# A change to a kernel

A Trainium2 kernel in Tile for eight cores. Each change is traced through the code before it is run; then its result is given, and at the end why.

## The inputs

From the reference program:

~~~python
kernel_name = 'mk_adaln_d2_jaxref_r4_4881b5'
~~~

The reference program's inputs, by name, type and shape, before any split over the cores:

~~~text
L0_attn_query: bfloat16 [4, 1024, 256]
L0_attn_Wq: bfloat16 [256, 256]
L0_attn_bq: bfloat16 [256]
L0_attn_Wk: bfloat16 [256, 256]
L0_attn_bk: bfloat16 [256]
L0_attn_Wv: bfloat16 [256, 256]
L0_attn_bv: bfloat16 [256]
L0_attn_Wo: bfloat16 [256, 256]
L0_attn_bo: bfloat16 [256]
L0_attn_conv_w: bfloat16 [16, 16, 3]
L0_attn_conv_b: bfloat16 [16]
L0_ffn_W_fc: bfloat16 [1024, 256]
L0_ffn_W_proj: bfloat16 [256, 1024]
L0_c: bfloat16 [4, 256]
L0_wmod: bfloat16 [256, 1536]
L1_attn_Wq: bfloat16 [256, 256]
L1_attn_bq: bfloat16 [256]
L1_attn_Wk: bfloat16 [256, 256]
L1_attn_bk: bfloat16 [256]
L1_attn_Wv: bfloat16 [256, 256]
L1_attn_bv: bfloat16 [256]
L1_attn_Wu: bfloat16 [256, 256]
L1_attn_bu: bfloat16 [256]
L1_attn_Wo: bfloat16 [256, 256]
L1_attn_bo: bfloat16 [256]
L1_attn_scale: bfloat16 [256]
L1_ffn_Wg: bfloat16 [256, 8]
L1_ffn_W1: bfloat16 [8, 256, 512]
L1_ffn_W2: bfloat16 [8, 256, 512]
L1_ffn_W3: bfloat16 [8, 512, 256]
L1_c: bfloat16 [4, 256]
L1_wmod: bfloat16 [256, 1536]
~~~

## The kernel

This version passes the check below. Parts that the changes do not touch are left out, as marked.

~~~python
import numpy as np
from concourse import mybir
import concourse.bass as bass
from concourse.masks import make_identity
F32 = mybir.dt.float32
F16 = mybir.dt.float16
BF = mybir.dt.bfloat16
FR = mybir.dt.float32r
A = mybir.ActivationFunctionType
O = mybir.AluOpType
AX = mybir.AxisListType.X
THETA = None
# ... lines 13 to 19 left out
def _thresholds():
    th = []
    for j in range(1, 6):
        lo, hi = 0.0, 4.0
        for _ in range(80):
            mid = 0.5 * (lo + hi)
            if _spike_count(mid) >= j:
                hi = mid
            else:
                lo = mid
        th.append(lo)
    return th
def input_shard_spec():
    b = ("core_a", "core_b")
    return {
# ... lines 35 to 42 stand in the diff
    nc = tc.nc
    out = outs[0]
    pe, act, dve, pool, sp = nc.tensor, nc.scalar, nc.vector, nc.gpsimd, nc.sync
    pid = nc.partition_id()
    hf = pid % 2
    table = np.zeros((8, 4), np.float32)
    for r in range(8):
        table[r] = [r % 2, 1 - r % 2, -(1 - r % 2), 0]
    flag_dram = nc.inline_tensor(table, name="flag_table")
    with (
        tc.sbuf_pool(name="const", bufs=1) as cp,
        tc.sbuf_pool(name="main", bufs=1) as mp,
        tc.sbuf_pool(name="work", bufs=2) as wp,
    ):
        _body(tc, nc, ins, outs[0], pid, hf, flag_dram, cp, mp, wp)
def _body(tc, nc, ins, out, pid, hf, flag_dram, cp, mp, wp):
    pe, act, dve, pool, sp = nc.tensor, nc.scalar, nc.vector, nc.gpsimd, nc.sync
    x_in = ins["L0_attn_query"]
    orecv = cp.tile([128, 8, 512], BF, name="orecv")
    srecv = cp.tile([128, 8, 256], BF, name="srecv")
    yrecv = [cp.tile([128, 8, 512], BF, name="yrecv%d" % i) for i in range(2)]
    kcm = tc.sbuf_pool(name="attk", bufs=1)
    kp = kcm.__enter__()
    scm = tc.sbuf_pool(name="stage0", bufs=1)
    s0 = scm.__enter__()
    xt = mp.tile([128, 8, 256], BF, name="xt")
    sp.dma_start(out=xt[:, 0:4, :], in_=x_in[0, bass.ds(hf * 512, 512), :].rearrange("(j p) e -> p j e", p=128))
    sp.dma_start(out=xt[:, 4:8, :], in_=x_in[0, bass.ds(512 - hf * 512, 512), :].rearrange("(j p) e -> p j e", p=128))
    def load(name, shape, src, eng=sp, dtype=BF, pool_=cp):
        t = pool_.tile(shape, dtype, name=name)
        eng.dma_start(out=t[:], in_=src)
        return t
    def stash(dst, src, eng=sp):
        eng.dma_start(out=dst, in_=src)
# ... lines 77 to 105 stand in the diff
    bvu1 = cp.tile([1, 512], BF, name="bvu1")
    sp.dma_start(out=bvu1[:, 0:256], in_=ins["L1_attn_bv"][:].rearrange("(a p) -> a p", a=1))
    sp.dma_start(out=bvu1[:, 256:512], in_=ins["L1_attn_bu"][:].rearrange("(a p) -> a p", a=1))
    bo1 = load("bo1", [1, 256], ins["L1_attn_bo"][:].rearrange("(a p) -> a p", a=1))
# ... lines 110 to 135 stand in the diff
    bmask = cp.tile([128, 4, 32], F32, name="bmask")
    pool.memset(bmask[:], 1.0)
    pool.affine_select(out=bmask[:], in_=bmask[:], pattern=[[-32, 4], [0, 32]], compare_op=O.is_ge, fill=0.0, base=0, channel_multiplier=1)
    pool.affine_select(out=bmask[:], in_=bmask[:], pattern=[[32, 4], [0, 32]], compare_op=O.is_ge, fill=0.0, base=31, channel_multiplier=-1)
    def rstd_of(var_ap, n, tag):
        v = wp.tile([128, 8], F32, name="rv_" + tag, tag="rv")
        r = wp.tile([128, 8], F32, name="rr_" + tag, tag="rr", bufs=4)
        pool.tensor_scalar(v[:, :n], var_ap, 1e-5, 1.0, op0=O.add, op1=O.mult)
        pool.tensor_tensor(r[:, :n], v[:, :n], phalf[:, :n], op=O.pow)
        return r
    def stats(src, mv):
# ... lines 147 to 354 stand in the diff
            for m in range(2):
                for n in range(2):
# ... lines 357 to 363 stand in the diff
            for kb in range(8):
                pe.transpose(ps[:, kb * 128 : kb * 128 + 128], P[i][:, kb * 128 : kb * 128 + 128], id16[:])
            PT[i] = ap.tile([128, 1024], F16, name="PT", tag="PT")
            if i % 2:
                dve.tensor_copy(PT[i][:], ps[:])
            else:
                act.activation(PT[i][:], ps[:], A.Copy)
# ... lines 371 to 401 stand in the diff
    x2 = mp.tile([128, 4, 256], F32, name="x2")
    x3 = mp.tile([128, 4, 256], F32, name="x3")
    theta = _thresholds()
    def norm_T(pp, x, cols, ci, dst, tag):
        for j in range(4):
            m_ = wp.tile([128, 2], F32, name="mv" + tag, tag="mvn", bufs=4)
            stats(x[:, j, :], m_[:])
            r = rstd_of(m_[:, 1:2], 1, tag + str(j))
            xn_ = wp.tile([128, 256], F16, name="xn" + tag, tag="xnn", bufs=4)
            dve.tensor_scalar(xn_[:], x[:, j, :], m_[:, 0:1], r[:, 0:1], op0=O.subtract, op1=O.mult)
            pt = pp.tile([128, 2, 128], F16, name="ptn" + tag, tag="ptn")
            for k in range(2):
                pe.transpose(pt[:, k, :], xn_[:, k * 128 : k * 128 + 128], id16[:])
            for k in range(2):
                act.activation(dst[:, k, j * 128 : j * 128 + 128], pt[:, k, :], A.Identity, scale=cols[:, ci + 2 + k : ci + 3 + k], bias=cols[:, ci + k : ci + k + 1])
    with tc.psum_pool(name="ps2", bufs=2) as pp:
        orot = mp.tile([128, 512], F16, name="orot")
        peer = orecv[:].rearrange("p (b h) f -> p b h f", h=2)
        dve.tensor_copy(orot[:].bitcast(BF), peer[:, bass.ds(pid // 2, 1), bass.ds(1 - hf, 1), :].rearrange("p a b f -> p (a b f)"))
        OT = mp.tile([128, 2, 512], F16, name="OT")
        for j in range(4):
# ... lines 423 to 435 stand in the diff
            for k in range(2):
                pe.matmul(ph[:], lhsT=wfcT[:, k, f * 128 : f * 128 + 128], rhs=h2[:, k, :], start=k == 0, stop=k == 1)
            rl = wp.tile([128, 512], F16, name="rl", tag="rl", bufs=3)
            act.activation(rl[:], ph[:], A.Relu)
            dve.tensor_tensor(hid[:, f, :], rl[:], rl[:], op=O.mult)
        gb5 = cp.tile([128, 256], F32, name="gb5")
        dve.tensor_scalar(gb5[:], gate0[:, 256:512], 0.2, None, op0=O.mult)
        for j in range(4):
            py = pp.tile([128, 256], F32, name="py", tag="px")
            for f in range(8):
                pe.matmul(py[:], lhsT=hid[:, f, j * 128 : j * 128 + 128], rhs=wpjT[:, f, :], start=f == 0, stop=f == 7)
            cnt = wp.tile([128, 256], BF, name="cnt", tag="cnt")
            dve.tensor_scalar(cnt[:], py[:], theta[0], None, op0=O.is_gt)
            for t in theta[1:]:
                dve.scalar_tensor_tensor(cnt[:], py[:], t, cnt[:], op0=O.is_gt, op1=O.add)
# ... lines 451 to 463 stand in the diff
        dve.tensor_copy(bqf[:, 2:4], bk1[:])
        dve.tensor_scalar(bqm[:], bqf[:], -1.0, None, op0=O.add)
        h3 = mp.tile([128, 2, 512], F16, name="h3")
        norm_T(pp, x2, cols1, 0, h3, "b")
    fcm.__exit__(None, None, None)
    l1cm = tc.sbuf_pool(name="l1", bufs=2, reuse_waits="tile")
    wp = l1cm.__enter__()
    q1 = wp.tile([128, 2, 512], F16, name="q1", bufs=1)
    k1 = wp.tile([128, 2, 512], F16, name="k1", bufs=1)
# ... lines 473 to 476 left out
        tc.psum_pool(name="psA", bufs=1) as pE,
        tc.psum_pool(name="psB", bufs=2) as pp,
        tc.psum_pool(name="psC", bufs=1) as pS,
    ):
        for i, (w, dst) in enumerate(((l1T["Wk"], k1), (l1T["Wq"], q1))):
            bi = 2 if i == 0 else 0
            for m in range(2):
                ps = pp.tile([128, 512], F32, name="pqk", tag="b")
# ... lines 485 to 491 left out
        for j in range(4):
            ps = pp.tile([128, 512], F32, name="pvu", tag="b")
# ... lines 494 to 497 left out
        for j in range(4):
            pt = pp.tile([128, 2, 128], F16, name="ptk", tag="b")
# ... lines 500 to 508 left out
        cc.remote_dma_broadcast_einops(srecv[:], St[:, 3].rearrange("p m f -> p (m f)"), remote_sem=cc.sems[1], repeat="R p f -> S p R f")
        cc.wait_inc(cc.sems[1], 16, acquire=[srecv[:]])
        Rm = wp.tile([128, 2, 128], BF, name="Rm", bufs=1)
        first = srecv[:].rearrange("p (b h) f -> p b h f", h=2)[:, :, 0, :]
# ... lines 513 to 527 left out
        for j in range(4):
# ... lines 529 to 548 left out
            pool.tensor_tensor(rm[:, 0:1], ss[:, 1:2], half[:], op=O.pow)
            dve.tensor_scalar(rm[:, 0:1], rm[:, 0:1], 1e-8, None, op0=O.add)
            dve.reciprocal(rm[:, 1:2], rm[:, 0:1])
            dve.scalar_tensor_tensor(z[:, j, :], po[:], rm[:, 1:2], vu[:, j, 256:512], op0=O.mult, op1=O.mult)
        zT = wp.tile([128, 2, 512], F16, name="zT", bufs=1)
        for j in range(4):
            pt = pp.tile([128, 2, 128], F16, name="ptz", tag="b")
            for m in range(2):
                pe.transpose(pt[:, m, :], z[:, j, m * 128 : m * 128 + 128], id16[:])
# ... lines 558 to 565 stand in the diff
    h4 = mp.tile([128, 2, 512], F16, name="h4")
    acc = mp.tile([128, 4, 256], F32, name="acc")
    with (
        tc.psum_pool(name="psH", bufs=2) as pH,
        tc.psum_pool(name="psY", bufs=2) as pY,
        tc.psum_pool(name="psG", bufs=1) as pG,
    ):
        norm_T(pG, x3, cols1, 4, h4, "c")
# ... lines 574 to 593 left out
        for e in range(8):
            g = wp.tile([128, 4, 512], F16, name="moeg", tag="moeg")
            for f in range(4):
                pa = pH.tile([128, 512], F32, name="pa", tag="pa")
                pb = pH.tile([128, 512], F32, name="pbm", tag="pb")
# ... lines 599 to 614 left out
        for g2 in range(2):
# ... lines 616 to 619 left out
            cc.remote_dma_broadcast_einops(yrecv[g2][:], ys[:, 2 * g2 : 2 * g2 + 2].rearrange("p j e -> p (j e)"), remote_sem=cc.sems[2 + g2], repeat="R p f -> S p R f")
        for g2 in range(2):
            cc.wait_inc(cc.sems[2 + g2], 16, acquire=[yrecv[g2][:]])
            dst = out[:, :, :].rearrange("b (h g j p) e -> g p (b h) j e", h=2, g=2, j=2, p=128)[g2]
            src = yrecv[g2][:].rearrange("p r (j e) -> p r j e", j=2)
# ... lines 625 to 629 left out
~~~

## The check

Each version is built for the chip and then run in the instruction-level simulator with its race detector on. The run must end, and the outputs must be finite and agree with the reference within bounds. A version can fail by a data race, a semaphore race, a deadlock, NaN or inf, wrong values, a read of memory that it has not written, or a refusal by the build. The simulator fills memory that was never written with NaN and refuses most reads of bytes that still belong to an earlier tile. Tile gives a tile its slot at its first write; tiles of one tag take their slots in the order in which the code first writes them, while other ready work may be reordered; a deadlock over slots is found when the kernel is built. The race detector takes semaphore waits and drains, with what follows from them, as order. Queue order serves between TensorE's matmuls and transposes, except in the row-tile case below; on another engine it does not order a compute instruction's write after an earlier compute instruction's read, whatever the distance. It also counts as data races, when nothing orders them, two engines on one PSUM bank and 32-partition quadrant, reads included; two matmuls from different row tiles of one tiling mode into one bank and quadrant; and two Pool instructions in which different Q7 cores both read or both write the same 16 partitions, the cores being counted from each operand's start partition. A wait on an engine's compute instruction covers its earlier compute instructions. Most reads of SBUF or PSUM bytes last written under another tensor's name are refused, padding included.

## Change 1, to the kernel above

~~~diff
--- before.py
+++ after.py
@@ -35,8 +35,6 @@
         "L0_attn_query": (b, None, None),
         "L0_c": (b, None),
         "L1_c": (b, None),
-        "L0_attn_Wv": ("hbm", None),
-        "L0_attn_bv": ("hbm",),
         "L0_attn_conv_w": ("hbm", None, None),
     }
 def kernel(tc, ins, outs):
@@ -77,29 +75,30 @@
         return dst
     def part(t, lo_, a):
         return lambda f: t[:].rearrange("p r f -> p (r f)")[:, lo_ : lo_ + a * f].rearrange("p (a f) -> p a f", a=a)
-    c0 = load("c0", [128, 2], ins["L0_c"][0].rearrange("(a p) -> p a", p=128))
-    wm0 = stash(part(orecv, 0, 2)(1536), ins["L0_wmod"][:, :].rearrange("(a p) f -> p a f", p=128))
+    c0 = load("c0", [128, 2], ins["L0_c"][0].rearrange("(a p) -> p a", p=128), act)
+    wm0a = stash(part(orecv, 0, 2)(512), ins["L0_wmod"][:, 0:512].rearrange("(a p) f -> p a f", p=128), act)
+    wk = load("wk", [128, 2, 256], ins["L0_attn_Wk"][:, :].rearrange("(a p) f -> p a f", p=128), act, pool_=s0)
     wq = load("wq", [128, 2, 256], ins["L0_attn_Wq"][:, :].rearrange("(a p) f -> p a f", p=128), act, pool_=s0)
-    wk = load("wk", [128, 2, 256], ins["L0_attn_Wk"][:, :].rearrange("(a p) f -> p a f", p=128), act, pool_=s0)
-    wv = load("wv", [128, 256], ins["L0_attn_Wv"][:, :], act, pool_=s0)
+    cw = load("cw", [16, 8, 3], ins["L0_attn_conv_w"][:, :, :].rearrange("o h t -> h o t"))
     flg = cp.tile([128, 4], F32, name="flg")
     sp.dma_start(out=flg[:], in_=flag_dram[bass.ds(pid, 1), :].broadcast_to([128, 4]))
-    cw = load("cw", [16, 8, 3], ins["L0_attn_conv_w"][:, :, :].rearrange("o h t -> h o t"))
+    bk0 = load("bk0", [128, 2], ins["L0_attn_bk"][:].rearrange("(a p) -> p a", p=128))
     bq0 = load("bq0", [128, 2], ins["L0_attn_bq"][:].rearrange("(a p) -> p a", p=128))
-    bk0 = load("bk0", [128, 2], ins["L0_attn_bk"][:].rearrange("(a p) -> p a", p=128))
-    bv0 = load("bv0", [1, 128], ins["L0_attn_bv"][:].rearrange("(a p) -> a p", a=1))
+    wv = s0.tile([128, 2, 256], BF, name="wv")
+    bv0 = cp.tile([128, 2], BF, name="bv0")
+    for i in range(2):
+        rows = bass.ds(hf * 128 if i == 0 else 128 - hf * 128, 128)
+        sp.dma_start(out=wv[:, i, :], in_=ins["L0_attn_Wv"][rows, :])
+        sp.dma_start(out=bv0[:, i : i + 1], in_=ins["L0_attn_bv"][rows].rearrange("(p a) -> p a", a=1))
+    wm0b = stash(part(orecv, 1024, 2)(1024), ins["L0_wmod"][:, 512:1536].rearrange("(a p) f -> p a f", p=128))
     bo0 = load("bo0", [1, 256], ins["L0_attn_bo"][:].rearrange("(a p) -> a p", a=1))
-    wo = s0.tile([128, 2, 256], BF, name="wo")
+    wo = cp.tile([128, 2, 256], BF, name="wo")
     wo_src = ins["L0_attn_Wo"]
     sp.dma_start(out=wo[:, :, 0:128], in_=wo_src[:, bass.ds(hf * 128, 128)].rearrange("(a p) f -> p a f", p=128))
     sp.dma_start(out=wo[:, :, 128:256], in_=wo_src[:, bass.ds(128 - hf * 128, 128)].rearrange("(a p) f -> p a f", p=128))
     wfc = stash(part(yrecv[0], 0, 8)(256), ins["L0_ffn_W_fc"][:, :].rearrange("(a p) f -> p a f", p=128))
     wpj = stash(part(yrecv[0], 2048, 2)(1024), ins["L0_ffn_W_proj"][:, :].rearrange("(a p) f -> p a f", p=128))
     c1 = load("c1", [128, 2], ins["L1_c"][0].rearrange("(a p) -> p a", p=128))
-    wm1 = stash(part(yrecv[1], 0, 2)(1536), ins["L1_wmod"][:, :].rearrange("(a p) f -> p a f", p=128))
-    l1w = {}
-    for i, n in enumerate(("Wq", "Wk", "Wv", "Wu", "Wo")):
-        l1w[n] = stash(part(srecv, 512 * i, 2)(256) if i < 4 else part(yrecv[1], 3072, 2)(256), ins["L1_attn_" + n][:, :].rearrange("(a p) f -> p a f", p=128))
     bq1 = load("bq1", [128, 2], ins["L1_attn_bq"][:].rearrange("(a p) -> p a", p=128))
     bk1 = load("bk1", [128, 2], ins["L1_attn_bk"][:].rearrange("(a p) -> p a", p=128))
     sc1 = load("sc1", [128, 2], ins["L1_attn_scale"][:].rearrange("(a p) -> p a", p=128))
@@ -110,26 +109,39 @@
     wg = load("wg", [128, 2, 8], ins["L1_ffn_Wg"][:, :].rearrange("(a p) f -> p a f", p=128))
     mw1 = cp.tile([128, 8, 2, 512], BF, name="mw1")
     mw2 = cp.tile([128, 8, 2, 512], BF, name="mw2")
-    mw3 = cp.tile([128, 8, 4, 256], BF, name="mw3")
     for h in range(2):
         e = slice(4 * h, 4 * h + 4)
         sp.dma_start(out=mw1[:, e], in_=ins["L1_ffn_W1"][e].rearrange("x (a p) f -> p x a f", p=128))
         sp.dma_start(out=mw2[:, e], in_=ins["L1_ffn_W2"][e].rearrange("x (a p) f -> p x a f", p=128))
-        sp.dma_start(out=mw3[:, e], in_=ins["L1_ffn_W3"][e].rearrange("x (a p) f -> p x a f", p=128))
+    QT = kp.tile([128, 2, 1024], FR, name="QT")
+    Kp = kp.tile([128, 2, 2, 514], F32, name="Kp")
+    V = kp.tile([128, 8, 8, 17], F16, name="V")
+    xT = s0.tile([128, 2, 1024], BF, name="xT")
+    rbc = s0.tile([128, 1024], F32, name="rbc")
+    wt = cp.tile([128, 2, 24], F32, name="wt")
+    wfcT = cp.tile([128, 2, 1024], BF, name="wfcT")
+    wpjT = cp.tile([128, 8, 256], BF, name="wpjT")
+    woTg = cp.tile([128, 2, 256], F16, name="woTg")
+    l1T = {n: cp.tile([128, 2, 256], BF, name="l1T" + n) for n in ("Wq", "Wk")}
+    l1vuT = cp.tile([128, 2, 512], BF, name="l1vuT")
+    l1oT = cp.tile([128, 2, 256], F16, name="l1oT")
+    sched = tc.manual_schedule()
+    sched.__enter__()
     id32 = cp.tile([128, 128], F32, name="id32")
+    id16 = cp.tile([128, 128], F16, name="id16")
+    idb = cp.tile([128, 128], BF, name="idb")
     make_identity(nc, id32[:])
-    id16 = cp.tile([128, 128], F16, name="id16")
+    dve.tensor_copy(idb[:], id32[:])
     dve.tensor_copy(id16[:], id32[:])
-    idb = cp.tile([128, 128], BF, name="idb")
-    dve.tensor_copy(idb[:], id32[:])
     phalf = cp.tile([128, 8], F32, name="phalf")
     pool.memset(phalf[:], -0.5)
-    ones_row = cp.tile([1, 128], BF, name="ones_row")
-    pool.memset(ones_row[:], 1.0)
     sel = cp.tile([16, 256], BF, name="sel")
     pool.memset(sel[:], 1.0)
     pool.affine_select(out=sel[:], in_=sel[:], pattern=[[1, 256]], compare_op=O.is_ge, fill=0.0, base=0, channel_multiplier=-16)
     pool.affine_select(out=sel[:], in_=sel[:], pattern=[[-1, 256]], compare_op=O.is_ge, fill=0.0, base=15, channel_multiplier=16)
+    ones_row = cp.tile([1, 128], F16, name="ones_row")
+    pool.memset(ones_row[:], 1.0)
+    pool.memset(V[:], 1.0)
     cmask = cp.tile([128, 128], F32, name="cmask")
     pool.memset(cmask[:], 1.0)
     pool.affine_select(out=cmask[:], in_=cmask[:], pattern=[[1, 128]], compare_op=O.is_ge, fill=0.0, base=0, channel_multiplier=-1)
@@ -147,208 +159,238 @@
         st = wp.tile([128, 6], F32, name="bst", tag="bst", bufs=4)
         dve.bn_stats(st[:], src)
         dve.bn_aggr(mv, st[:])
+    def vcopy(d, s):
+        dve.tensor_copy(d, s)
+    def acopy(d, s):
+        act.activation(d, s, A.Copy)
     def silu_col(c, tag):
         t = cp.tile([128, 2], F32, name="sct" + tag)
         cf = cp.tile([128, 2], F32, name="scf" + tag)
         s = cp.tile([128, 2], F32, name="scs" + tag)
+        s2 = cp.tile([128, 2, 2], F16, name="scp" + tag)
         act.activation(t[:], c[:], A.Tanh, scale=0.5)
         dve.tensor_scalar(cf[:], c[:], 0.5, None, op0=O.mult)
         dve.scalar_tensor_tensor(s[:], t[:], 1.0, cf[:], op0=O.add, op1=O.mult)
-        s16 = cp.tile([128, 2], F16, name="sch" + tag)
-        dve.tensor_copy(s16[:], s[:])
-        return s, s16
-    def modulation(pp, c, wm, tag):
-        s, s16 = silu_col(c, tag)
-        pc = pp.tile([128, 8], F32, name="pc" + tag, tag="small")
-        for i, v in enumerate((0, 1, 3, 4)):
+        dve.tensor_copy(s2[:, 0, :], s[:])
+        dve.tensor_tensor(s2[:, 1, :], s[:], s2[:, 0, :], op=O.subtract)
+        return s2
+    def columns(ps, s2, wsl, vs, tag):
+        n = 2 * len(vs)
+        for i, v in enumerate(vs):
             for hh in range(2):
                 for k in range(2):
-                    pe.matmul(pc[:, 2 * i + hh : 2 * i + hh + 1], lhsT=wm[:, k, v * 256 + hh * 128 : v * 256 + hh * 128 + 128],
-                              rhs=s16[:, k : k + 1], start=k == 0, stop=k == 1)
-        cols = cp.tile([128, 8], F32, name="cols" + tag)
-        dve.tensor_copy(cols[:], pc[:])
-        dve.tensor_scalar(cols[:, 2:4], pc[:, 2:4], 1.0, None, op0=O.add)
-        dve.tensor_scalar(cols[:, 6:8], pc[:, 6:8], 1.0, None, op0=O.add)
-        wgf = s0.tile([128, 2, 512], F32, name="wgf" + tag, tag="wgf", bufs=1)
-        pool.tensor_copy(wgf[:, :, 0:256], wm[:, :, 512:768])
-        pool.tensor_copy(wgf[:, :, 256:512], wm[:, :, 1280:1536])
-        sb = s0.tile([128, 2, 128], F32, name="scb" + tag, tag="scb")
+                    pe.matmul(ps[:, 2 * i + hh : 2 * i + hh + 1], lhsT=wsl(v)[:, k, hh * 128 : hh * 128 + 128],
+                              rhs=s2[:, 0, k : k + 1], start=k == 0, stop=k == 1)
+        cols = cp.tile([128, n], F32, name="cols" + tag)
+        dve.tensor_copy(cols[:], ps[:, 0:n])
+        for i in range(1, len(vs), 2):
+            dve.tensor_scalar(cols[:, 2 * i : 2 * i + 2], ps[:, 2 * i : 2 * i + 2], 1.0, None, op0=O.add)
+        return cols
+    def gates(ps, s2, wsl, tag, scratch):
+        for g_, v in enumerate((2, 5)):
+            i = 0
+            for z_ in range(2):
+                for k in range(2):
+                    pe.matmul(ps[:, g_ * 256 : g_ * 256 + 256], lhsT=s2[:, z_, k : k + 1].to_broadcast([128, 128]), rhs=wsl(v)[:, k, :], start=i == 0, stop=i == 3)
+                    i += 1
+        g = cp.tile([128, 512], F32, name="gate" + tag)
+        ab = scratch.tile([128, 512], F32, name="gab" + tag, tag="gab", bufs=1)
+        act.activation(ab[:], ps[:], A.Abs, scale=2.0)
+        dve.tensor_scalar(g[:], ps[:], 0.0, 0.5, op0=O.is_ge, op1=O.subtract)
+        dve.scalar_tensor_tensor(g[:], ab[:], 0.5, g[:], op0=O.max, op1=O.mult)
+        return g
+    pcm = tc.psum_pool(name="ps0", bufs=2)
+    pp = pcm.__enter__()
+    def transpose_x(n):
+        ps = pp.tile([128, 2, 4, 128], BF, name="trx", tag="trw")
         for k in range(2):
-            dve.tensor_copy(sb[:, k, :], s[:, k : k + 1].to_broadcast([128, 128]))
-        pg = pp.tile([128, 512], F32, name="pg" + tag, tag="small")
-        for k in range(2):
-            pe.matmul(pg[:], lhsT=sb[:, k, :], rhs=wgf[:, k, :], start=k == 0, stop=k == 1)
-        g = cp.tile([128, 512], F32, name="gate" + tag)
-        ab = s0.tile([128, 512], F32, name="gab" + tag, tag="gab", bufs=1)
-        act.activation(ab[:], pg[:], A.Abs, scale=2.0)
-        dve.tensor_scalar(g[:], pg[:], 0.0, 0.5, op0=O.is_ge, op1=O.subtract)
-        dve.scalar_tensor_tensor(g[:], ab[:], 0.5, g[:], op0=O.max, op1=O.mult)
-        return cols, g
-    hi = s0.tile([128, 2, 1024], F16, name="hi")
-    lo = s0.tile([128, 2, 1024], F16, name="lo")
-    QT = kp.tile([128, 2, 1024], FR, name="QT")
-    Kp = kp.tile([128, 2, 2, 514], F32, name="Kp")
-    V = kp.tile([128, 8, 8, 17], F16, name="V")
-    pool.memset(V[:], 1.0)
-    wqT = cp.tile([128, 2, 256], BF, name="wqT")
-    wkT = cp.tile([128, 2, 256], BF, name="wkT")
-    wvT = cp.tile([128, 2, 128], BF, name="wvT")
-    wt = cp.tile([128, 2, 24], F32, name="wt")
-    wfcT = cp.tile([128, 2, 1024], BF, name="wfcT")
-    wpjT = cp.tile([128, 8, 256], BF, name="wpjT")
-    woTg = cp.tile([128, 2, 256], F16, name="woTg")
-    l1T = {n: cp.tile([128, 2, 256], BF, name="l1T" + n) for n in ("Wq", "Wk")}
-    l1vuT = cp.tile([128, 2, 512], BF, name="l1vuT")
-    l1oT = cp.tile([128, 2, 256], F16, name="l1oT")
-    xb = mp.tile([128, 4, 256], F32, name="xb")
-    with tc.psum_pool(name="ps0", bufs=2) as pp:
-        def transw(dsts, blocks, copy):
-            ps = pp.tile([128, 8, 128], BF, name="trw", tag="trw")
-            for i, b in enumerate(blocks):
-                pe.transpose(ps[:, i, :], b, idb[:])
-            for d, sl in dsts:
-                copy(d, ps[:, sl, :])
-        def vcopy(d, s):
-            dve.tensor_copy(d, s)
-        def acopy(d, s):
-            act.activation(d, s, A.Copy)
-        transw([(wkT[:].rearrange("p k (a f) -> p (k a) f", a=2), slice(0, 4)), (wqT[:].rearrange("p k (a f) -> p (k a) f", a=2), slice(4, 8))],
-               [wk[:, a, k * 128 : k * 128 + 128] for k in range(2) for a in range(2)]
-               + [wq[:, a, k * 128 : k * 128 + 128] for k in range(2) for a in range(2)], acopy)
-        transw([(wvT[:], slice(0, 2))], [wv[:, k * 128 : k * 128 + 128] for k in range(2)], acopy)
-        cols0, gate0 = modulation(pp, c0, wm0, "0")
-        pw = pp.tile([128, 2, 24], F32, name="pw", tag="small")
-        for m in range(2):
-            pe.matmul(pw[:, m, :], lhsT=sel[:, m * 128 : m * 128 + 128], rhs=cw[:].rearrange("h o t -> h (o t)"), start=True, stop=True)
-        dve.tensor_copy(wt[:], pw[:])
-        sa16 = cp.tile([128, 2], F16, name="sa16")
-        dve.tensor_copy(sa16[:], cols0[:, 0:2])
-        pb = pp.tile([128, 4], F32, name="pb", tag="small")
-        for i, w in enumerate((wqT, wkT)):
-            for m in range(2):
+            for jj in range(4):
+                pe.transpose(ps[:, k, jj, :], xt[:, 4 * n + jj, k * 128 : k * 128 + 128], idb[:])
+        acopy(xT[:, :, n * 512 : n * 512 + 512], ps[:].rearrange("p k j f -> p k (j f)"))
+    mv = cp.tile([128, 8, 2], F32, name="mv0")
+    r = cp.tile([128, 8], F32, name="r0")
+    r2 = cp.tile([128, 2, 8], F16, name="r2")
+    def x_stats(n):
+        js = slice(4 * n, 4 * n + 4)
+        for j in range(4 * n, 4 * n + 4):
+            stats(xt[:, j, :], mv[:, j, :])
+        pool.tensor_scalar(r[:, js], mv[:, js, 1], 1e-5, 1.0, op0=O.add, op1=O.mult)
+        pool.tensor_tensor(r[:, js], r[:, js], phalf[:, js], op=O.pow)
+    def r_split(n):
+        js = slice(4 * n, 4 * n + 4)
+        dve.tensor_copy(r2[:, 0, js], r[:, js])
+        dve.tensor_tensor(r2[:, 1, js], r[:, js], r2[:, 0, js], op=O.subtract)
+    def r_row(n):
+        pr = pp.tile([128, 512], F32, name="pr", tag="prj")
+        for j in range(4):
+            for z_ in range(2):
+                jj = 4 * n + j
+                pe.matmul(pr[:, j * 128 : j * 128 + 128], lhsT=r2[:, z_, jj : jj + 1].to_broadcast([128, 128]), rhs=id16[:], start=z_ == 0, stop=z_ == 1)
+        acopy(rbc[:, n * 512 : n * 512 + 512], pr[:])
+    rs = cp.tile([128, 2, 3, 2], F32, name="rs")
+    nmean = cp.tile([128, 3, 2], F32, name="nmean")
+    prow = pp.tile([128, 512], F32, name="prow", tag="prow", bufs=1)
+    def shift(i, w, a):
+        junk = s0.tile([128, 256], BF, name="wjunk", tag="wjunk", bufs=2)
+        dve.scalar_tensor_tensor(junk[:], prow[:, 0:256], 1.0, w[:, a, :], op0=O.mult, op1=O.mult, accum_out=rs[:, 1, i, a : a + 1])
+    def scaled(i, w, a):
+        wf = s0.tile([128, 256], F32, name="wf", tag="wf", bufs=4)
+        dve.scalar_tensor_tensor(wf[:], prow[:, 256:512], 1.0, w[:, a, :], op0=O.add, op1=O.mult, accum_out=rs[:, 0, i, a : a + 1])
+        dve.tensor_scalar(nmean[:, i, a : a + 1], rs[:, 0, i, a : a + 1], -1.0 / 256.0, None, op0=O.mult)
+        return wf
+    def part_hi(i, a, wf):
+        h = s0.tile([128, 256], F16, name="wh", tag="wh", bufs=4)
+        act.activation(h[:], wf[:], A.Identity, bias=nmean[:, i, a : a + 1])
+        return h
+    def part_lo(i, a, wf, h):
+        l = s0.tile([128, 256], F16, name="wl", tag="wl", bufs=4)
+        dve.scalar_tensor_tensor(l[:], wf[:], nmean[:, i, a : a + 1], h[:], op0=O.add, op1=O.subtract)
+        return l
+    def weight_parts(i, w):
+        wf = [scaled(i, w, a) for a in range(2)]
+        h = [part_hi(i, a, wf[a]) for a in range(2)]
+        l = [part_lo(i, a, wf[a], h[a]) for a in range(2)]
+        return h, l
+    def weight_T(i, parts):
+        ts = []
+        for z_ in range(2):
+            t = s0.tile([128, 2, 256], F16, name="wT%d%d" % (i, z_))
+            ps = pp.tile([128, 2, 2, 128], F16, name="trq", tag="trw")
+            for a in range(2):
                 for k in range(2):
-                    pe.matmul(pb[:, 2 * i + m : 2 * i + m + 1], lhsT=w[:, k, m * 128 : m * 128 + 128], rhs=sa16[:, k : k + 1], start=k == 0, stop=k == 1)
-        bqk = cp.tile([128, 4], F32, name="bqk")
-        dve.tensor_tensor(bqk[:, 0:2], pb[:, 0:2], bq0[:], op=O.add)
-        dve.tensor_scalar(bqk[:, 0:2], bqk[:, 0:2], 0.25, None, op0=O.mult)
-        dve.tensor_tensor(bqk[:, 2:4], pb[:, 2:4], bk0[:], op=O.add)
-        padc = cp.tile([128, 2, 2], F32, name="padc")
-        dve.tensor_scalar(padc[:, 0, :], bqk[:, 2:4], flg[:, 2:3], None, op0=O.mult)
-        dve.tensor_scalar(padc[:, 1, :], bqk[:, 2:4], flg[:, 0:1], -1.0, op0=O.mult, op1=O.mult)
-        mv = cp.tile([128, 8, 2], F32, name="mv0")
-        for j in range(8):
-            stats(xt[:, j, :], mv[:, j, :])
-        for n in range(2):
-            xn = s0.tile([128, 4, 256], F32, name="xn", tag="xn", bufs=2)
-            r = rstd_of(mv[:, 4 * n : 4 * n + 4, 1], 4, "n%d" % n)
-            for j in range(4):
-                jj = 4 * n + j
-                dve.tensor_scalar(xn[:, j, :], xt[:, jj, :], mv[:, jj, 0:1], r[:, j : j + 1], op0=O.subtract, op1=O.mult)
-            for k in range(2):
-                pt = pp.tile([128, 512], F32, name="ptx", tag="ptx")
-                for j in range(4):
-                    pe.transpose(pt[:, j * 128 : j * 128 + 128], xn[:, j, k * 128 : k * 128 + 128], id32[:])
-                s = slice(n * 512, n * 512 + 512)
-                act.activation(hi[:, k, s], pt[:], A.Copy, scale=cols0[:, 2 + k : 3 + k])
-                dve.scalar_tensor_tensor(lo[:, k, s], pt[:], cols0[:, 2 + k : 3 + k], hi[:, k, s], op0=O.mult, op1=O.subtract)
-        def project(w, m, n):
-            ps = pp.tile([128, 512], F32, name="prj", tag="prj")
-            i = 0
-            for src in (hi, lo):
-                for k in range(2):
-                    pe.matmul(ps[:], lhsT=w[:, k, m * 128 : m * 128 + 128], rhs=src[:, k, n * 512 : n * 512 + 512], start=i == 0, stop=i == 3)
-                    i += 1
-            return ps
-        for m in range(2):
-            for n in range(2):
-                ps = project(wkT, m, n)
-                act.activation(Kp[:, m, n, 1:513], ps[:], A.Copy)
-            for n, col, src, f, c in ((0, 0, (1, 512), 0, 0), (1, 513, (0, 1), 0, 0), (0, 513, (1, 1), 1, 1), (1, 0, (0, 512), 1, 1)):
-                dve.tensor_scalar(Kp[:, m, n, col : col + 1], Kp[:, m, src[0], src[1] : src[1] + 1], flg[:, f : f + 1], padc[:, c, m : m + 1], op0=O.mult, op1=O.add)
-        for n in (1, 0):
-            for m in range(2):
-                ps = project(wqT, m, n)
-                act.activation(QT[:, m, n * 512 : n * 512 + 512], ps[:], A.Identity, scale=0.25, bias=bqk[:, m : m + 1])
-        sab = cp.tile([128, 2, 128], F16, name="sab")
-        for k in range(2):
-            dve.tensor_copy(sab[:, k, :], cols0[:, k : k + 1].to_broadcast([128, 128]))
-        for j in range(8):
-            ps = pp.tile([128, 128], F32, name="prv", tag="prj")
-            for k in range(2):
-                pe.matmul(ps[:], lhsT=hi[:, k, j * 128 : j * 128 + 128], rhs=wvT[:, k, :], start=k == 0, stop=False)
-            for k in range(2):
-                pe.matmul(ps[:], lhsT=sab[:, k, :], rhs=wvT[:, k, :], start=False, stop=False)
-            pe.matmul(ps[:], lhsT=ones_row[:], rhs=bv0[:], start=False, stop=True)
-            act.activation(V[:, j, :, 0:16], ps[:].rearrange("p (o d) -> p o d", o=8), A.Copy)
-        Kc = {}
-        def conv(o, m, eng):
-            if m == 0:
-                Kc[o] = kp.tile([128, 2, 1024], FR, name="kc", tag="kc", bufs=3)
-            taps = [Kp[:, m, :, t : t + 512] for t in range(3)]
-            w = [wt[:, m, 3 * o + t : 3 * o + t + 1] for t in range(3)]
-            dst = Kc[o][:, m, :].rearrange("p (s f) -> p s f", s=2)
-            if eng is dve:
-                a = kp.tile([128, 2, 512], F32, name="cva", tag="cva", bufs=1)
-                dve.tensor_scalar(a[:], taps[0], w[0], None, op0=O.mult)
-                dve.scalar_tensor_tensor(a[:], taps[1], w[1], a[:], op0=O.mult, op1=O.add)
-                dve.scalar_tensor_tensor(dst, taps[2], w[2], a[:], op0=O.mult, op1=O.add)
-            else:
-                a = kp.tile([128, 2, 512], F32, name="cpa", tag="cpa", bufs=1)
-                b = kp.tile([128, 2, 512], F32, name="cpb", tag="cpb", bufs=1)
-                pool.tensor_scalar(a[:], taps[0], w[0], 0.0, op0=O.mult, op1=O.add)
-                pool.tensor_scalar(b[:], taps[1], w[1], 0.0, op0=O.mult, op1=O.add)
-                pool.tensor_tensor(a[:], a[:], b[:], op=O.add)
-                pool.tensor_scalar(b[:], taps[2], w[2], 0.0, op0=O.mult, op1=O.add)
-                pool.tensor_tensor(dst, a[:], b[:], op=O.add)
-        for o in range(2):
-            for m in range(2):
-                conv(o, m, dve)
-        pbo = pp.tile([128, 256], F32, name="pbo", tag="small")
-        pe.matmul(pbo[:], lhsT=ones_row[:], rhs=bo0[:], start=True, stop=True)
-        tg = s0.tile([128, 256], F32, name="tg0", tag="tg")
-        dve.tensor_tensor(tg[:], pbo[:], gate0[:, 0:256], op=O.mult)
-        for j in range(4):
-            dve.tensor_tensor(xb[:, j, :], xt[:, j, :], tg[:], op=O.add)
-        pso = pp.tile([128, 8, 128], BF, name="trw", tag="trw")
-        for a in range(2):
-            for k in range(2):
-                pe.transpose(pso[:, k * 2 + a, :], wo[:, a, k * 128 : k * 128 + 128], idb[:])
-        for k in range(2):
-            dve.tensor_tensor(woTg[:, k, :], pso[:, 2 * k : 2 * k + 2, :].rearrange("p a f -> p (a f)"), gate0[:, 0:256], op=O.mult)
-        for k in range(2):
-            transw([(wfcT[:, k, :].rearrange("p (a f) -> p a f", a=8), slice(0, 8))], [wfc[:, a, k * 128 : k * 128 + 128] for a in range(8)], acopy)
-        for a in range(2):
-            transw([(wpjT[:, :, a * 128 : a * 128 + 128], slice(0, 8))], [wpj[:, a, f * 128 : f * 128 + 128] for f in range(8)], acopy)
-        transw([(l1T[n][:].rearrange("p k (a f) -> p (k a) f", a=2), slice(4 * i, 4 * i + 4)) for i, n in enumerate(("Wq", "Wk"))],
-               [l1w[n][:, a, k * 128 : k * 128 + 128] for n in ("Wq", "Wk") for k in range(2) for a in range(2)], acopy)
-        transw([(l1vuT[:].rearrange("p k (i a f) -> p (k i a) f", i=2, a=2), slice(0, 8))],
-               [l1w[n][:, a, k * 128 : k * 128 + 128] for k in range(2) for n in ("Wv", "Wu") for a in range(2)], acopy)
-        cols1, gate1 = modulation(pp, c1, wm1, "1")
-        pso = pp.tile([128, 8, 128], BF, name="trw3", tag="trw")
-        for k in range(2):
-            for a in range(2):
-                pe.transpose(pso[:, k * 2 + a, :], l1w["Wo"][:, a, k * 128 : k * 128 + 128], idb[:])
-        sc1f = cp.tile([128, 2], F32, name="sc1f")
-        dve.tensor_copy(sc1f[:], sc1[:])
-        for k in range(2):
-            dve.scalar_tensor_tensor(l1oT[:, k, :], pso[:, 2 * k : 2 * k + 2, :].rearrange("p a f -> p (a f)"), sc1f[:, k : k + 1], gate1[:, 0:256], op0=O.mult, op1=O.mult)
+                    pe.transpose(ps[:, k, a, :], parts[z_][a][:, k * 128 : k * 128 + 128], id16[:])
+            (vcopy if z_ else acopy)(t[:].rearrange("p k (a f) -> p (k a) f", a=2), ps[:].rearrange("p k a f -> p (k a) f"))
+            ts.append(t)
+        return ts
+    def project(w, m, n):
+        ps = pp.tile([128, 512], F32, name="prj", tag="prj")
+        i = 0
+        for z_ in range(2):
+            for k in range(2):
+                pe.matmul(ps[:], lhsT=w[z_][:, k, m * 128 : m * 128 + 128], rhs=xT[:, k, n * 512 : n * 512 + 512], start=i == 0, stop=i == 3)
+                i += 1
+        return ps
+    def k_out(m, n):
+        ps = project(wkT, m, n)
+        dve.tensor_tensor(Kp[:, m, n, 1:513], ps[:], rbc[:, n * 512 : n * 512 + 512], op=O.mult)
+    def k_pads(m):
+        for n, col, src, f, c in ((0, 0, (1, 512), 0, 0), (1, 513, (0, 1), 0, 0), (0, 513, (1, 1), 1, 1), (1, 0, (0, 512), 1, 1)):
+            act.activation(Kp[:, m, n, col : col + 1], Kp[:, m, src[0], src[1] : src[1] + 1], A.Identity, scale=flg[:, f : f + 1], bias=padc[:, c, m : m + 1])
+    def q_scale(m, n):
+        ps = project(wqT, m, n)
+        qf = s0.tile([128, 512], F32, name="qf", tag="qf", bufs=2)
+        dve.tensor_tensor(qf[:], ps[:], rbc[:, n * 512 : n * 512 + 512], op=O.mult)
+        act.activation(QT[:, m, n * 512 : n * 512 + 512], qf[:], A.Identity, scale=0.25, bias=bq[:, m : m + 1])
+    Kc = {}
+    def conv_steps(o, m, eng):
+        if m == 0:
+            Kc[o] = kp.tile([128, 2, 1024], FR, name="kc", tag="kc", bufs=4)
+        taps = [Kp[:, m, :, t : t + 512] for t in range(3)]
+        w = [wt[:, m, 3 * o + t : 3 * o + t + 1] for t in range(3)]
+        dst = Kc[o][:, m, :].rearrange("p (s f) -> p s f", s=2)
+        if eng is dve:
+            a = kp.tile([128, 2, 512], F32, name="cva", tag="cva", bufs=2)
+            first = (lambda: act.activation(a[:], taps[1], A.Copy, scale=w[1])) if o == 0 else (lambda: dve.tensor_scalar(a[:], taps[1], w[1], None, op0=O.mult))
+            return [
+                first,
+                lambda: dve.scalar_tensor_tensor(a[:], taps[0], w[0], a[:], op0=O.mult, op1=O.add),
+                lambda: dve.scalar_tensor_tensor(dst, taps[2], w[2], a[:], op0=O.mult, op1=O.add),
+            ]
+        a = kp.tile([128, 2, 512], F32, name="cpa", tag="cpa", bufs=1)
+        b = kp.tile([128, 2, 512], F32, name="cpb", tag="cpb", bufs=1)
+        return [
+            lambda: pool.tensor_scalar(a[:], taps[0], w[0], 0.0, op0=O.mult, op1=O.add),
+            lambda: pool.tensor_scalar(b[:], taps[1], w[1], 0.0, op0=O.mult, op1=O.add),
+            lambda: pool.tensor_tensor(a[:], a[:], b[:], op=O.add),
+            lambda: pool.tensor_scalar(b[:], taps[2], w[2], 0.0, op0=O.mult, op1=O.add),
+            lambda: pool.tensor_tensor(dst, a[:], b[:], op=O.add),
+        ]
+    def conv(o, m, eng):
+        for f in conv_steps(o, m, eng):
+            f()
+    s_0 = silu_col(c0, "0")
+    x_stats(0)
+    transpose_x(0)
+    for k in range(2):
+        pe.matmul(prow[:], lhsT=s_0[:, 0, k : k + 1].to_broadcast([128, 128]), rhs=wm0a[:, k, :], start=k == 0, stop=k == 1)
+    transpose_x(1)
+    kparts = weight_parts(1, wk)
+    x_stats(1)
+    wkT = weight_T(1, kparts)
+    for a in range(2):
+        shift(1, wk, a)
+    bk = cp.tile([128, 2], F32, name="bk")
+    dve.tensor_tensor(bk[:], rs[:, 1, 1, :], bk0[:], op=O.add)
+    padc = cp.tile([128, 2, 2], F32, name="padc")
+    dve.tensor_scalar(padc[:, 0, :], bk[:], flg[:, 2:3], None, op0=O.mult)
+    dve.tensor_scalar(padc[:, 1, :], bk[:], flg[:, 0:1], -1.0, op0=O.mult, op1=O.mult)
+    pw = pp.tile([128, 2, 24], F32, name="pw", tag="small", bufs=1)
+    for m in range(2):
+        pe.matmul(pw[:, m, :], lhsT=sel[:, m * 128 : m * 128 + 128], rhs=cw[:].rearrange("h o t -> h (o t)"), start=True, stop=True)
+    r_split(0)
+    r_row(0)
+    r_split(1)
+    r_row(1)
+    dve.tensor_copy(wt[:], pw[:])
+    k_out(0, 0)
+    k_out(0, 1)
+    k_pads(0)
+    qparts = weight_parts(0, wq)
+    c00 = conv_steps(0, 0, dve)
+    c01 = conv_steps(0, 1, dve)
+    c00[0]()
+    k_out(1, 0)
+    k_out(1, 1)
+    k_pads(1)
+    c00[1]()
+    c01[0]()
+    c00[2]()
+    wqT = weight_T(0, qparts)
+    for a in range(2):
+        shift(0, wq, a)
+    bq = cp.tile([128, 2], F32, name="bq")
+    dve.tensor_tensor(bq[:], rs[:, 1, 0, :], bq0[:], op=O.add)
+    dve.tensor_scalar(bq[:], bq[:], 0.25, None, op0=O.mult)
+    q_scale(0, 1)
+    q_scale(1, 1)
+    c01[1]()
+    c01[2]()
+    wvT = s0.tile([128, 2, 128], F16, name="wvT")
+    wf = scaled(2, wv, 0)
+    vh = part_hi(2, 0, wf)
+    psv = pp.tile([128, 2, 128], F16, name="trv", tag="trw")
+    for k in range(2):
+        pe.transpose(psv[:, k, :], vh[:, k * 128 : k * 128 + 128], id16[:])
+    acopy(wvT[:], psv[:])
+    for j2 in range(4):
+        ps = pp.tile([128, 2, 128], F32, name="prv", tag="prj")
+        for jj in range(2):
+            j = 2 * j2 + jj
+            for k in range(2):
+                pe.matmul(ps[:, jj, :], lhsT=xT[:, k, j * 128 : j * 128 + 128], rhs=wvT[:, k, :], start=k == 0, stop=k == 1)
+            act.activation(V[:, j, :, 0:16], ps[:, jj, :].rearrange("p (o d) -> p o d", o=8), A.Copy, scale=r[:, j : j + 1])
+    q_scale(0, 0)
+    q_scale(1, 0)
+    for a in range(2):
+        shift(2, wv, a)
+    cv = cp.tile([128, 2], F32, name="cv")
+    dve.tensor_tensor(cv[:], rs[:, 1, 2, :], bv0[:], op=O.add)
+    pcm.__exit__(None, None, None)
     scm.__exit__(None, None, None)
-    cc_cm = tc.collective(replica_groups=[list(range(8))], shared_outs=[orecv[:], srecv[:], yrecv[0][:], yrecv[1][:]], sems=4)
-    cc = cc_cm.__enter__()
-    for o in range(2, 8):
-        for m in range(2):
-            conv(o, m, pool)
     Oo = mp.tile([128, 4, 8, 16], F16, name="Oo")
     Own = mp.tile([128, 4, 8, 16], F16, name="Own")
     ORDER = [4, 5, 6, 7, 0, 1, 2, 3]
     units = [(o, q) for o in range(8) for q in ORDER]
+    w0 = lambda v: wm0b[:, :, v * 256 - 512 : v * 256 - 256]
+    late = {}
     with (
-        tc.psum_pool(name="psS", bufs=2) as pS,
-        tc.psum_pool(name="psT", bufs=2) as pT,
-        tc.psum_pool(name="psO", bufs=2) as pO,
-        tc.sbuf_pool(name="att", bufs=3) as ap,
+        tc.psum_pool(name="psS", bufs=3, reuse_waits="tile") as pS,
+        tc.psum_pool(name="psT", bufs=1, reuse_waits="tile") as pT,
+        tc.psum_pool(name="psO", bufs=1, reuse_waits="tile") as pO,
+        tc.sbuf_pool(name="att", bufs=3, reuse_waits="tile") as ap,
     ):
         P, PT, OP = {}, {}, {}
+        Obank = pO.tile([128, 2, 8, 17], F32, name="Obank")
         def scores(i):
             o, q = units[i]
             S = pS.tile([128, 1024], F32, name="S", tag="S")
@@ -357,7 +399,9 @@
                     pe.matmul(S[:, n * 512 : n * 512 + 512], lhsT=QT[:, m, q * 128 : q * 128 + 128], rhs=Kc[o][:, m, n * 512 : n * 512 + 512], start=m == 0, stop=m == 1)
             nm = ap.tile([128, 1], F32, name="nm", tag="nm", bufs=4)
             dve.tensor_reduce(nm[:], S[:], axis=AX, op=O.max, negate=True)
-            P[i] = ap.tile([128, 1024], F16, name="P", tag="P")
+            return S, nm
+        def expo(i, S, nm):
+            P[i] = ap.tile([128, 1024], F16, name="P", tag="P", bufs=4)
             act.activation(P[i][:], S[:], A.Exp, bias=nm[:])
         def transp(i):
             ps = pT.tile([128, 1024], F16, name="pt", tag="pt")
@@ -371,31 +415,80 @@
             del P[i]
         def av(i):
             o, q = units[i]
-            if q == 4:
-                OP[o] = pO.tile([128, 8, 17], F32, name="op", tag="op")
             for kb in range(8):
-                pe.matmul(OP[o][:, q, :], lhsT=PT[i][:, kb * 128 : kb * 128 + 128], rhs=V[:, kb, o, :], start=kb == 0, stop=kb == 7)
+                pe.matmul(Obank[:, o % 2, q, :], lhsT=PT[i][:, kb * 128 : kb * 128 + 128], rhs=V[:, kb, o, :], start=kb == 0, stop=kb == 7)
             del PT[i]
+        def norm_o(i):
+            o, q = units[i]
             if q in (7, 3):
                 g = 4 if q == 7 else 0
                 rc = ap.tile([128, 4], F32, name="rc", tag="rc")
-                dve.reciprocal(rc[:], OP[o][:, g : g + 4, 16])
+                dve.reciprocal(rc[:], Obank[:, o % 2, g : g + 4, 16])
                 dst = Oo if q == 7 else Own
-                dve.tensor_tensor(dst[:, :, o, :], OP[o][:, g : g + 4, 0:16], rc[:].unsqueeze(2).to_broadcast([128, 4, 16]), op=O.mult)
+                dve.tensor_tensor(dst[:, :, o, :], Obank[:, o % 2, g : g + 4, 0:16], rc[:].unsqueeze(2).to_broadcast([128, 4, 16]), op=O.mult)
+        def side_w(dsts, blocks, copy):
+            ps = pT.tile([128, 8, 128], BF, name="ptw", tag="pt")
+            for i, b in enumerate(blocks):
+                pe.transpose(ps[:, i, :], b, idb[:])
+            copy(dsts, ps)
+        def side_gate():
+            late["gate0"] = gates(pT.tile([128, 512], F32, name="ptg", tag="pt"), s_0, w0, "0", ap)
+        def side_cols():
+            late["cols0"] = columns(pT.tile([128, 8], F32, name="ptc", tag="pt"), s_0, w0, (3, 4), "0")
+        def side_wo():
+            def out_(d, ps):
+                for k in range(2):
+                    dve.tensor_tensor(woTg[:, k, :], ps[:, 2 * k : 2 * k + 2, :].rearrange("p a f -> p (a f)"), late["gate0"][:, 0:256], op=O.mult)
+            side_w(None, [wo[:, a, k * 128 : k * 128 + 128] for k in range(2) for a in range(2)], out_)
+            late["gbo"] = cp.tile([1, 256], F16, name="gbo")
+            dve.tensor_tensor(late["gbo"][:], bo0[:], late["gate0"][0:1, 0:256], op=O.mult)
+        def side_fc(k, copy):
+            side_w(wfcT[:, k, :].rearrange("p (a f) -> p a f", a=8), [wfc[:, a, k * 128 : k * 128 + 128] for a in range(8)], lambda d, ps: copy(d, ps[:]))
+        def side_pj(a, copy):
+            side_w(wpjT[:, :, a * 128 : a * 128 + 128], [wpj[:, a, f * 128 : f * 128 + 128] for f in range(8)], lambda d, ps: copy(d, ps[:]))
+        side = {6: side_gate, 9: side_cols, 12: side_wo, 15: lambda: side_fc(0, acopy), 18: lambda: side_fc(1, vcopy), 21: lambda: side_pj(0, acopy), 24: lambda: side_pj(1, vcopy)}
+        for o in (1, 2, 3):
+            for m in range(2):
+                conv(o, m, pool)
         n = len(units)
         for i in range(n + 3):
-            if i < n:
-                scores(i)
+            if i == 5:
+                c4 = [f for m in range(2) for f in conv_steps(4, m, dve)]
+            if i in (5, 8, 12, 15, 18, 21):
+                c4.pop(0)()
+            if i in (13, 20, 28):
+                for m in range(2):
+                    conv({13: 5, 20: 6, 28: 7}[i], m, pool)
+            if i == 34:
+                cc_cm = tc.collective(replica_groups=[list(range(8))], shared_outs=[orecv[:], srecv[:], yrecv[0][:], yrecv[1][:]], sems=4)
+                cc = cc_cm.__enter__()
+            sc = scores(i) if i < n else None
+            if 0 <= i - 3 < n:
+                av(i - 3)
+                norm_o(i - 3)
             if 0 <= i - 2 < n:
                 transp(i - 2)
-            if 0 <= i - 3 < n:
-                av(i - 3)
+            if sc:
+                expo(i, *sc)
+            if i in side:
+                side[i]()
             if i - 3 == n - 5:
                 cc.remote_dma_broadcast_einops(orecv[:], Oo[:].rearrange("p j o d -> p (j o d)").bitcast(BF), remote_sem=cc.sems[0], repeat="R p f -> S p R f")
                 cc.wait_inc(cc.sems[0], 16, acquire=[orecv[:]])
+    sched.__exit__(None, None, None)
+    cols0, gate0, gbo = late["cols0"], late["gate0"], late["gbo"]
     kcm.__exit__(None, None, None)
     lcm = tc.sbuf_pool(name="late", bufs=1, reuse_waits="tile")
     mp = lcm.__enter__()
+    l1w = {n: mp.tile([128, 2, 256], BF, name="l1" + n) for n in ("Wk", "Wq", "Wv", "Wu", "Wo")}
+    wm1 = mp.tile([128, 2, 1536], BF, name="wm1")
+    sp.dma_start(out=wm1[:], in_=ins["L1_wmod"][:, :].rearrange("(a p) f -> p a f", p=128))
+    for n, t in l1w.items():
+        sp.dma_start(out=t[:], in_=ins["L1_attn_" + n][:, :].rearrange("(a p) f -> p a f", p=128))
+    mw3 = mp.tile([128, 8, 4, 256], BF, name="mw3")
+    for h in range(2):
+        e = slice(4 * h, 4 * h + 4)
+        sp.dma_start(out=mw3[:, e], in_=ins["L1_ffn_W3"][e].rearrange("x (a p) f -> p x a f", p=128))
     fcm = tc.sbuf_pool(name="ffn", bufs=2, reuse_waits="tile")
     wp = fcm.__enter__()
     x1 = mp.tile([128, 4, 256], F32, name="x1")
@@ -423,13 +516,15 @@
             pt = pp.tile([128, 2, 128], F16, name="pto", tag="ptn")
             pe.transpose(pt[:, 0, :], Own[:, j].rearrange("p o d -> p (o d)"), id16[:])
             pe.transpose(pt[:, 1, :], orot[:, j * 128 : j * 128 + 128], id16[:])
-            act.activation(OT[:, :, j * 128 : j * 128 + 128], pt[:], A.Copy)
+            for k in range(2):
+                act.activation(OT[:, k, j * 128 : j * 128 + 128], pt[:, k, :], A.Identity, bias=cv[:, k : k + 1])
             px = pp.tile([128, 256], F32, name="px", tag="px")
             for k in range(2):
-                pe.matmul(px[:], lhsT=OT[:, k, j * 128 : j * 128 + 128], rhs=woTg[:, k, :], start=k == 0, stop=k == 1)
-            dve.tensor_tensor(x1[:, j, :], px[:], xb[:, j, :], op=O.add)
+                pe.matmul(px[:], lhsT=OT[:, k, j * 128 : j * 128 + 128], rhs=woTg[:, k, :], start=k == 0, stop=False)
+            pe.matmul(px[:], lhsT=ones_row[:], rhs=gbo[:], start=False, stop=True)
+            dve.tensor_tensor(x1[:, j, :], px[:], xt[:, j, :], op=O.add)
         h2 = mp.tile([128, 2, 512], F16, name="h2")
-        norm_T(pp, x1, cols0, 4, h2, "a")
+        norm_T(pp, x1, cols0, 0, h2, "a")
         hid = wp.tile([128, 8, 512], BF, name="hid", bufs=1)
         for f in range(8):
             ph = pp.tile([128, 512], F32, name="ph", tag="ph")
@@ -451,13 +546,28 @@
             sg = wp.tile([128, 256], F32, name="sg", tag="sg")
             dve.tensor_tensor(sg[:], cnt[:], gb5[:], op=O.mult)
             dve.tensor_tensor(x2[:, j, :], sg[:], x1[:, j, :], op=O.add)
-        pbo = pp.tile([128, 256], F32, name="pbo1", tag="px")
-        pe.matmul(pbo[:], lhsT=ones_row[:], rhs=bo1[:], start=True, stop=True)
-        tg = wp.tile([128, 256], F32, name="tg1", tag="tg", bufs=1)
-        dve.tensor_tensor(tg[:], pbo[:], gate1[:, 0:256], op=O.mult)
-        x2b = mp.tile([128, 4, 256], F32, name="x2b")
-        for j in range(4):
-            dve.tensor_tensor(x2b[:, j, :], x2[:, j, :], tg[:], op=O.add)
+        def transw(dst, blocks, copy):
+            ps = pp.tile([128, 8, 128], BF, name="trw", tag="ptn")
+            for i, b in enumerate(blocks):
+                pe.transpose(ps[:, i, :], b, idb[:])
+            if copy:
+                copy(dst, ps[:, 0 : len(blocks), :])
+            return ps
+        for n in ("Wk", "Wq"):
+            transw(l1T[n][:].rearrange("p k (a f) -> p (k a) f", a=2), [l1w[n][:, a, k * 128 : k * 128 + 128] for k in range(2) for a in range(2)], acopy)
+        transw(l1vuT[:].rearrange("p k (i a f) -> p (k i a) f", i=2, a=2),
+               [l1w[n][:, a, k * 128 : k * 128 + 128] for k in range(2) for n in ("Wv", "Wu") for a in range(2)], acopy)
+        s_1 = silu_col(c1, "1")
+        w1 = lambda v: wm1[:, :, v * 256 : v * 256 + 256]
+        cols1 = columns(pp.tile([128, 8], F32, name="pc1", tag="px"), s_1, w1, (0, 1, 3, 4), "1")
+        gate1 = gates(pp.tile([128, 512], F32, name="pg1", tag="ph"), s_1, w1, "1", wp)
+        pso = transw(None, [l1w["Wo"][:, a, k * 128 : k * 128 + 128] for k in range(2) for a in range(2)], None)
+        sc1f = cp.tile([128, 2], F32, name="sc1f")
+        dve.tensor_copy(sc1f[:], sc1[:])
+        for k in range(2):
+            dve.scalar_tensor_tensor(l1oT[:, k, :], pso[:, 2 * k : 2 * k + 2, :].rearrange("p a f -> p (a f)"), sc1f[:, k : k + 1], gate1[:, 0:256], op0=O.mult, op1=O.mult)
+        gbo1 = cp.tile([1, 256], F16, name="gbo1")
+        dve.tensor_tensor(gbo1[:], bo1[:], gate1[0:1, 0:256], op=O.mult)
         bqf = cp.tile([128, 4], F32, name="bqf")
         bqm = cp.tile([128, 4], F32, name="bqm")
         dve.tensor_copy(bqf[:, 0:2], bq1[:])
@@ -558,8 +668,9 @@
             act.activation(zT[:, :, j * 128 : j * 128 + 128], pt[:], A.Copy)
             px = pp.tile([128, 256], F32, name="px3", tag="b")
             for m in range(2):
-                pe.matmul(px[:], lhsT=zT[:, m, j * 128 : j * 128 + 128], rhs=l1oT[:, m, :], start=m == 0, stop=m == 1)
-            dve.tensor_tensor(x3[:, j, :], px[:], x2b[:, j, :], op=O.add)
+                pe.matmul(px[:], lhsT=zT[:, m, j * 128 : j * 128 + 128], rhs=l1oT[:, m, :], start=m == 0, stop=False)
+            pe.matmul(px[:], lhsT=ones_row[:], rhs=gbo1[:], start=False, stop=True)
+            dve.tensor_tensor(x3[:, j, :], px[:], x2[:, j, :], op=O.add)
     l1cm.__exit__(None, None, None)
     mcm = tc.sbuf_pool(name="moe", bufs=2, reuse_waits="tile")
     wp = mcm.__enter__()
~~~

### Trace

1. Hunks in order.
   - The shard spec drops Wv and bv.
   - Loads: wm0 is split into wm0a and wm0b inside `orecv`; `wv` becomes [128,2,256]; `wo` moves to `cp`; the layer-1 weights and mw3 leave this section.
   - `tc.manual_schedule()` opens; `ones_row` becomes F16.
   - Stage 0 folds the norm into centred weights. `ps0` has tags trw, prj, prow and small.
   - Attention: `kc` gets 4 slots, `cva` 2, `psS` 3, `psT` 1, and there is one `Obank`. Side work and convolutions move into the loop, and the collective is entered at i=34.
   - The late pool gets the l1w, wm1 and mw3 loads.
   - Output projections add the bias by a K=1 matmul. Layer-1 transposes move to `ps2`.

2. Staging bytes. `orecv` has 8·512=4096 elements per partition. wm0a covers 0..1023 and wm0b covers 1024..3071, so they are disjoint. `w0(v)` slices `v*256-512`: v=2 gives 0:256, 3 gives 256:512, 4 gives 512:768, 5 gives 768:1024. All lie inside the 1024 columns held.

3. Could remote data land in `orecv` or `yrecv[0]` while staged weights are still needed? Their last readers are prow (stage 0), `side_gate` (i=6), `side_cols` (i=9), and wfc/wpj in the sides at 15, 18, 21 and 24. The collective takes them as `shared_outs` at i=34, after every reader in the code. `srecv` and `yrecv[1]` are now unwritten before that point; their first readers follow `cc.wait_inc(... acquire=[...])`, which hands them over.

4. PSUM in stage 0: trw 2 slots ([128,2,4,128] BF = 2048 B), prj 2, prow 1, small 1: 6 banks. In attention S is 4096 B = 2 banks × 3 = 6, pt 1, and Obank 2·8·17·4=1088 B = 1 bank: exactly 8. In `ps2` the tags ptn, px and ph at 2 slots give 6; trw is 2048 B and pg1 2048 B, one bank each.

5. Does one Obank break accumulation? Each group is `start=kb == 0, stop=kb == 7`, eight consecutive kb on one column range before the next q opens. A `first_mm` clears the bits of the whole bank but not its data, as the Trainium skill's PSUM page states, so finished columns survive. DVE's `norm_o` reads the same bank that PE writes next; both accesses are of one tile, and Tile serializes two engines on one bank of a tensor. `o % 2` is overwritten two o later, after q=3 normalised it.

6. Norm folding. `scaled` forms w·(1+scale) and its row sum; nmean = −sum/256; the high part is F16(w+nmean) and the low part the remainder. Then Σ(w−w̄)x = Σw(x−mean), and `k_out` multiplies by `rbc`. `rbc` is the matmul of r broadcast as lhsT with `id16`: out[m,n]=r[n], in two F16 parts. prow columns 0:256 are shift and 256:512 scale, matching `prow[:, 256:512]` with 1.0 added. `rs[:, 1, i, a]` carries shift·w, to which bk0 or bq0 (laid out `(a p) -> p a`) is added. The padding keeps its old formula, now on ScalarE with flg as scale and padc as bias.

7. V. `wv[:,0]` is rows hf·128 and `wv[:,1]` the peer's; only a=0 makes `wvT`, 8·16=128 columns. The bias leaves V and enters after softmax: `bias=cv[:, k : k + 1]`, with k=0 for Own and k=1 for `orot`. Attention weights sum to one, so it is equivalent; `wo` columns are ordered own then peer. Both halves of `cv` are filled by `shift(2, wv, a)`, a=0,1, and bv0 is loaded in the same order.

8. Operand legality. Each stt takes one PSUM operand (prow) and one SBUF operand. F16 against BF matmuls appear before the change too (`h2` with `wfcT`). Pool's new work, x_stats and the convolutions, touches only SBUF. A zero-step lhsT is a step of 0 elements within the partition; the Trainium skill's TensorE page gives fast weight load a column step range that includes 0. The accumulators `rs` are F32. Transposes match dtypes: idb for BF, id16 for F16.

9. Slots in stage 0. wf is taken 2+2+1 times over 4 slots; the fifth follows the K parts' last reads. wh is likewise 5 over 4, wl 4 over 4. trw order is trx, trx, trq, trq, trq, trq, trv, each copied out before its second successor. prj: pr, pr, then the projections, each read right after being written. `prow` has its own slot and lives to the last `shift`, before `pcm.__exit__`.

10. kc slots by hand. Kc[0..3] fill four. c4's pops come at i=5, 8, 12, 15, 18, 21; Kc[4]'s first write is the third pop, i=12, and Kc[0]'s last read is scores(7). That closes. Kc[5] is written by Pool at i=13, but Kc[1]'s last read is scores(15): the write stands before the release in the code. Likewise Kc[6] at 20 against scores(23), and Kc[7] at 28 against scores(31).

11. Is that a cycle? Pool stops at `tensor_tensor(dst, ...)` until PE finishes scores(15). scores(14) and (15) need QT, Kc[1] (written by Pool earlier) and S slots freed by DVE and ACT. From i=13 to 15 those engines do reduce, exp, transposes, norms, sides on `pT`, and c4's step at 15, none reading Pool's new output. Kc[5] is first read at scores(40). Pool then resumes; i=20 and i=28 behave alike, and the collective at 34 comes after scores(31). With order held per engine there is no cycle. How `manual_schedule` assigns slots is not shown; a single global order would stop here.

12. Other loop slots. P has 4: expo(i) follows transp(i−2), so three are live. PT has 3, pt 1, each copied before the next use. cva: c00, c01, then c4's two, with the earlier pair finished. cpa/cpb are reused in Pool's own sequence under Tile's waits.

13. Tail. `Oo` is complete at unit 59 (o=7, q=7); av(59) runs at i=62 = n−2, before the broadcast in that trip. cols0 is now 4 wide (v=3,4), and `norm_T(... cols0, 0 ...)` reads 0..3. cols1 stays 8 wide. gbo = bo0·gate0 replaces `tg`; px closes with `stop=True` on the bias matmul. x1 adds raw `xt`, x2 replaces x2b. l1w, wm1 and mw3 are loaded in the late pool before their readers. attk (about 66 KiB) is freed before late (about 55 KiB) opens, so space does not tighten there.

14. Weighing. The arithmetic, banks and handover hold. The riskiest new access is Pool's write of Kc[5] at i=13 ahead of scores(14) and (15); it closes because nothing those scores need follows it on Pool. A pass is expected, with a build-time slot deadlock as the main alternative.

Verdict before the run: it passes the check (chance of passing: 74 in 100).

### Result

The version passed the check.

## Why change 1 passed

A near version deadlocked:

~~~text
concourse.bass_interp.DeadlockException: Deadlock detected!
Tile kc_755 (needed by I-1148, InstTensorScalarPtr from kernel.py::297) is waiting for a slot of tag 'kc' (without tag= or offset=, a tile's tag is its name) of pool 'attk' (bufs=4); all of that tag's slots are held by kc_1036, kc_530, kc_545, kc_758.
If the tiles on a line above must be live at the same time, raise bufs= for their tag or give some of them another tag.
Core 0, ins I-1155, InstTensorReduce from kernel.py::401 deadlocked waiting for instruction I-1148, InstTensorScalarPtr from kernel.py::297 to start in instruction I-1155
[cut]
~~~

From that version to this one:

~~~diff
--- before.py
+++ after.py
@@ -453,13 +453,12 @@
         n = len(units)
         for i in range(n + 3):
-            if i in (8, 16, 24):
-                o = {8: 5, 16: 6, 24: 7}[i]
-                if i == 8:
-                    c4 = [f for m in range(2) for f in conv_steps(4, m, dve)]
+            if i == 5:
+                c4 = [f for m in range(2) for f in conv_steps(4, m, dve)]
+            if i in (5, 8, 12, 15, 18, 21):
+                c4.pop(0)()
+            if i in (13, 20, 28):
                 for m in range(2):
-                    conv(o, m, pool)
-            if 8 <= i < 32 and i % 4 == 3:
-                c4.pop(0)()
-            if i == 26:
+                    conv({13: 5, 20: 6, 28: 7}[i], m, pool)
+            if i == 34:
                 cc_cm = tc.collective(replica_groups=[list(range(8))], shared_outs=[orecv[:], srecv[:], yrecv[0][:], yrecv[1][:]], sems=4)
                 cc = cc_cm.__enter__()
~~~

The easiest break is the `kc` tag in the attention loop: four slots for eight `Kc` tiles, with DVE both writing `Kc[4]` and doing every `tensor_reduce`. A tile gets its slot at its first write, in code order (the check's rule).

Here `if i in (5, 8, 12, 15, 18, 21)` puts the third `c4.pop(0)()`, the first write of `Kc[4]`, at i=12, ahead of `conv({13: 5, 20: 6, 28: 7}[i], m, pool)`. `Kc[4]` therefore takes the slot of `Kc[0]`, last read by scores(7), whose reduce DVE has already passed. `Kc[5]`, `Kc[6]` and `Kc[7]` wait for scores(15), (23) and (31), but those waits sit on Pool, and no score up to 31 needs what follows on Pool.

In the near version Pool wrote `Kc[5]` at 8 and `Kc[6]` at 16, while `i % 4 == 3` put the `Kc[4]` write at 19. It then needed the slot of `Kc[2]`, last read by scores(23), and DVE's later reduces stood behind it. The message matches: `kc_755` (likely `Kc[4]`) waits for a slot, and the reduce I-1155 waits for I-1148 to start. The holders are likely `Kc[2]`, `Kc[3]`, `Kc[5]` and `Kc[6]`.

On a chip. No chip run of this version is shown, and a pass in the simulator leaves that open.

The trace in hindsight. The forecast was right. Step 10 decided it: `Kc[4]` is first written at i=12, after scores(7), with `Kc[5]` at 13; step 11 clears Pool's early waits.

Step 8 is false: "Each stt takes one PSUM operand (prow)". Only those in `shift` and `scaled` read `prow`; those in `part_lo`, `conv_steps` and `gates` read SBUF tensors. Step 12 is false: "three are live". After transp(i−2) and expo(i), P[i−1] and P[i] remain, which is two.

Step 14 calls Pool's `Kc[5]` write the riskiest; the near run shows it was DVE's `Kc[4]` write. The pass settles step 11's doubt about `manual_schedule`. Step 13's "about 55 KiB" rests on left-out lines; the printed `late` tiles sum to 52 KiB.

To carry over. When tiles of one tag are written ahead of use from several engines, list their first writes in code order, give each the slot it inherits, and check that the slot's last reader needs nothing queued later on the writing engine.
